# A change to a kernel

A Trainium2 kernel in Tile for eight cores. Each change is traced through the code before it is run; then its result is given, and at the end why.

## The reference

~~~python
import numpy as np
import jax
import jax.numpy as jnp
def _softmax(x, axis=-1):
    return jax.nn.softmax(x, axis=axis)
def _gelu(x):
    return jax.nn.gelu(x, approximate=True)
def _silu(x):
    return jax.nn.silu(x)
def _sigmoid(x):
    return jax.nn.sigmoid(x)
def _layernorm(x, axis=-1, eps=1e-05):
    m = jnp.mean(x, axis=axis, keepdims=True)
    v = jnp.var(x, axis=axis, keepdims=True)
    return (x - m) / jnp.sqrt(v + eps)
def _scatter_add(tgt, idx, src, axis=0):
    return tgt.at[idx].add(src)
def _segment_sum(src, seg, n):
    return jax.ops.segment_sum(src, seg, n)
kernel_name = 'mk_rec_standalone_d1_rec_r8_cd14e1'
def setup_float32(seed: int=0):
    np.random.seed(seed)
    _w = jnp.asarray
    def _rec_inputs():
        import jax
        import jax.numpy as jnp
        _rk = jax.random.key(0)
        r_F = -7.10856e-05 + 0.999911 * jax.random.normal(jax.random.fold_in(_rk, 1), (2048, 64, 128), jnp.float32)
        return r_F
    r_F = _rec_inputs()
    def _L0_rec_setup():
        import jax, jax.numpy as jnp
        import numpy as np
        B, NF, D = (1024, 64, 128)
        key = jax.random.key(0)
        k1, k2, k3, k4 = jax.random.split(key, 4)
        F = jax.random.normal(k1, (B, NF, D), dtype=jnp.float32)
        W = jax.random.normal(k2, (NF, NF, D), dtype=jnp.float32) * 0.05
        K_w = jax.random.normal(k3, (D, D), dtype=jnp.float32) * (1.0 / np.sqrt(D))
        Q_w = jax.random.normal(k4, (D, D), dtype=jnp.float32) * (1.0 / np.sqrt(D))
        return {'F': F, 'W': W, 'K_w': K_w, 'Q_w': Q_w}
    _L0_rec_all = _L0_rec_setup()
    _L0_rec_in = {k: v for k, v in _L0_rec_all.items() if k in ('W', 'K_w', 'Q_w')}
    del _L0_rec_all
    return {'r_F': r_F, 'L0_rec_W': _L0_rec_in['W'], 'L0_rec_K_w': _L0_rec_in['K_w'], 'L0_rec_Q_w': _L0_rec_in['Q_w']}
def reference_float32(r_F, L0_rec_W, L0_rec_K_w, L0_rec_Q_w):
    import jax
    import jax.numpy as jnp
    def _L0_rec_ref(F, W, K_w, Q_w):
        import jax, jax.numpy as jnp
        import numpy as np
        B, NF, D = (1024, 64, 128)
        Kf = jnp.einsum('bjd,ed->bje', F, K_w)
        S = jnp.einsum('bid,bjd->bij', F, Kf)
        out = jnp.einsum('bij,ijd->bid', S, W)
        out = out + jnp.einsum('bid,ed->bie', F, Q_w)
        return out
    y = _L0_rec_ref(r_F, L0_rec_W, L0_rec_K_w, L0_rec_Q_w)
    return y
_drawn_inputs = setup_float32
def setup_float32(seed=0):
    import zlib
    import numpy as np
    out = dict(_drawn_inputs(seed))
    spreads = {}
    factors = {}
    for name, (base, spread) in spreads.items():
        noise = np.random.default_rng([zlib.crc32(name.encode()), seed]).standard_normal(out[name].shape)
        drawn = base * np.exp(spread * noise) if base else spread * noise
        out[name] = jnp.asarray(drawn.astype(out[name].dtype))
    for name, factor in factors.items():
        out[name] = (out[name] * factor).astype(out[name].dtype)
    return out
def setup_inputs():
    return {k: jnp.asarray(v).astype(jnp.bfloat16) for k, v in setup_float32(0).items()}
def reference(**inputs):
    out = reference_float32(**{k: v.astype(jnp.float32) for k, v in inputs.items()})
    return jax.tree.map(lambda v: v.astype(jnp.bfloat16), out)
~~~

## The kernel

This version passes the check below.

~~~python
import contextlib
import numpy as np
from concourse import mybir
import concourse.bass as bass
from concourse.kernels.custom_comms.operand import get_peer_info
from concourse.libnrt import PhysicalAddress
from concourse.replica_groups import logical_to_physical_core_id
from concourse.masks import make_identity
BF = mybir.dt.bfloat16
F32 = mybir.dt.float32
ET = mybir.EngineType
NF, D = 64, 128
ROUNDS = [16] + [32] * 8 + [16]
NE = 3
NR = len(ROUNDS)
EARLY = sum(ROUNDS[:NE])
RU = 6
FBUFS = 2
FIRST = [(0, 0, 0), (0, 1, 0), (0, 0, 1), (0, 0, 2), (0, 2, 0), (0, 0, 4), (0, 1, 1), (0, 1, 4), (0, 2, 1),
         (0, 3, 0), (0, 2, 4), (0, 3, 1), (0, 3, 4), (1, 0, 0), (1, 1, 0)]
UNITS = [(r, slice(t, t + 8)) for r, nb in enumerate(ROUNDS) for t in range(0, nb // 2, 8)]
def ranks(r):
    return range(8) if r < NE else range(4, 8) if r == NR - 1 else range(1, 8)
def groups(r, k=0):
    return [(1, 2), (2, 4), (4, 8)] if r == k == 0 else [(1, 4), (4, 8)] if r < 2 else [(max(1, ranks(r)[0]), 8)]
def pieces(r, ts):
    cuts = [0, 2, 4, 6, 8] if r == 0 else [0, 2, 4, 8] if r == 1 and ts.start == 0 else [0, 4, 8] if r < 3 else [0, 8]
    return [slice(ts.start + a, ts.start + b) for a, b in zip(cuts, cuts[1:])]
def input_shard_spec():
    return {}
def diag(ap, step, n):
    l = [list(x) for x in ap.ap]
    return bass.AP(ap.tensor, ap.offset, l[:2] + [[step, n]] + l[2:])
def rank_pa(arm, rank):
    logical = arm.logical - arm.logical % 8 + rank
    phys = logical_to_physical_core_id(logical, arm.node_id_4)
    return PhysicalAddress.from_phys(phys, node_id=arm.node_id_4)
def batch0(rank, r):
    if r < NE:
        return 8 * sum(ROUNDS[:r]) + rank * ROUNDS[r]
    if r == NR - 1:
        return 8 * EARLY + (rank - 4) * ROUNDS[r]
    return 8 * EARLY + 4 * ROUNDS[-1] + 7 * sum(ROUNDS[NE:r]) + (rank - 1) * ROUNDS[r]
def rows(x, b0, nb):
    return x[b0:b0 + nb].rearrange("b (h t) d -> (b h) t d", t=nb // 2)
def kernel(tc, ins, outs):
    nc = tc.nc
    F, W, Kw, Qw = ins["r_F"], ins["L0_rec_W"], ins["L0_rec_K_w"], ins["L0_rec_Q_w"]
    out = outs[0]
    with contextlib.ExitStack() as es:
        E = es.enter_context
        const = E(tc.sbuf_pool(name="const", bufs=1))
        opool = E(tc.sbuf_pool(name="opool", bufs=1))
        work = E(tc.sbuf_pool(name="work", bufs=1))
        loads = E(tc.sbuf_pool(name="loads", bufs=1))
        rpool = E(tc.sbuf_pool(name="rpool", bufs=1))
        psum = E(tc.psum_pool(name="psum", bufs=1))
        osb = [opool.tile([128, nb // 2, D], BF, name=f"o{r}") for r, nb in enumerate(ROUNDS)]
        recv = [rpool.tile([128, 7, 8, D], BF, name=f"recv{k}") for k in range(RU)]
        wt = [const.tile([128, 16, D], BF, name=f"wt{k}") for k in range(2)]
        wsh = [const.tile([128, 2, D], BF, name=f"wsh{k}") for k in range(2)]
        ksb = const.tile([128, D], BF, name="ksb")
        qsb = const.tile([128, D], BF, name="qsb")
        qT = const.tile([128, D], BF, name="qT")
        ident = const.tile([128, 128], BF, name="ident")
        warm = const.tile([128, 512], BF, name="warm")
        scr = const.tile([128, 8], BF, name="scr")
        fts = {}
        def f_tile(r):
            T = ROUNDS[r] // 2
            bufs = 1 if T == 8 else FBUFS
            fts[r] = loads.tile([128, T, D], BF, name=f"f{T}", tag=f"f{T}", bufs=bufs)
        n_first = sum(1 for nb in ROUNDS[:NE] if nb == 16)
        for r in range(NE + 1):
            f_tile(r)
        pid = nc.scalar.partition_id()
        lsem = [tc.alloc_semaphore(f"ld{k}") for k in range(2)]
        def load_f(r):
            f_tile(r)
            n = ROUNDS[r]
            with tc.tile_critical(name=f"load{r}", done={(lsem[r % 2], 16): [fts[r]]}):
                nc.scalar.dma_start(
                    out=fts[r][:], in_=rows(F[bass.ds(pid * n + batch0(0, r), n)], 0, n),
                    cond=(pid != 0), cond_hint=True).then_inc(lsem[r % 2], 16)
        E(tc.manual_schedule())
        NU = len(UNITS)
        NC = NU - RU
        NP = sum(len(groups(u[0], k)) for u in UNITS[:RU] for k in range(len(pieces(*u))))
        cc = E(tc.collective(replica_groups=[list(range(8))], shared_outs=[x[:] for x in recv] + [x[:] for x in wt],
                             sems=NP + RU + 3, alternate_barrier_sems=True))
        it = iter(cc.sems)
        rs = [[[next(it) for _ in groups(u[0], k)] for k in range(len(pieces(*u)))] for u in UNITS[:RU]]
        for u in range(RU, NU):
            rs.append([[rs[u - RU][-1][-1]]])
        cs = [next(it) for _ in range(RU)] * 2
        wsem = [next(it) for _ in range(2)]
        done = next(it)
        nc.gpsimd.dma_start(out=ksb[:], in_=Kw[:, :])
        make_identity(nc, ident[:])
        nc.vector.memset(warm[:], 0.0)
        nc.gpsimd.dma_start(out=qsb[:], in_=Qw[:, :])
        nc.scalar.copy(scr[:], warm[:, 0:8])
        st = {nb: [const.tile([128, 32, 128], BF, name=f"st{nb}_{k}") for k in range(nb // 16)] for nb in (16, 32)}
        nc.vector.memset(st[16][0][:], 0.0)
        nc.gpsimd.memset(st[32][0][:], 0.0)
        def after(x, y):
            tc.add_manual_dep(x.ins, y.ins.name, mybir.DependencyInfo(
                mybir.DependencyClass.Sync, mybir.DependencyReason.DATA))
        for arm in tc.SwitchCoreId([ET.SP], n=128):
            me = arm.logical % 8
            f0, f1 = (rows(F, batch0(me, r), ROUNDS[r]) for r in range(2))
            for h in range(2):
                nc.sync.dma_start(out=fts[0][:, h * 4:h * 4 + 4], in_=f0[:, h * 4:h * 4 + 4])
            for k in range(2):
                for h in range(2):
                    i0 = h * 32 + (me // 2) * 8 + k * 4 + (me % 2) * 2
                    last_shard = nc.sync.dma_start(out=wsh[k][h * 64:h * 64 + 64],
                                                   in_=W[i0:i0 + 2].rearrange("i j d -> j i d"))
                nc.sync.dma_start(out=fts[1][:, k * 8:k * 8 + 8], in_=f1[:, k * 8:k * 8 + 8])
        for k in range(2):
            inc = cc.remote_dma_broadcast_einops(wt[k][:].rearrange("p (r u) d -> p r (u d)", r=8),
                                                 wsh[k][:].rearrange("p u d -> p (u d)"),
                                                 remote_sem=wsem[k], repeat="R p f -> S p R f", local_sem=done)
            cc.wait_inc(wsem[k], inc, acquire=[wt[k][:]])
        nc.gpsimd.memset(st[32][1][:], 0.0)
        def evac(e, o, i):
            return nc.vector.tensor_copy(o, i) if e == 0 else nc.scalar.copy(o, i)
        pw = psum.tile([128, 512], F32, name="pw", tag="o1")
        def filler(n):
            for _ in range(n):
                nc.tensor.matmul(pw[:, 0:128], warm[:, 0:128], warm[:, 0:128], start=True, stop=True)
        ctx, left = {}, {}
        def begin(r):
            nb = ROUNDS[r]
            c = dict(nb=nb, T=nb // 2, nih=128 // nb, A=64 // nb, g={})
            c["ft"] = work.tile([128, nb, 64], BF, name="ft", tag="ft", bufs=3)
            c["ftc"] = c["ft"][:].rearrange("d b i -> d (b i)")
            c["ftf"] = c["ft"][:].rearrange("d b (h t) -> d (b h) t", t=c["T"])
            c["S"] = st[nb][r % len(st[nb])]
            ctx[r] = c
        def TR(r, k, tag=None):
            c = ctx[r]
            if r == 0:
                for h in range(2):
                    p = psum.tile([128, 4, 128], BF, name="pft", tag=f"{('ft', 's')[h]}{k}")
                    for t in range(2):
                        nc.tensor.transpose(p[:, t, :], fts[r][:, k * 4 + h * 2 + t, :], ident[:])
                    t0 = k * 4 + h * 2
                    evac(h, c["ftf"][:, :, t0:t0 + 2].rearrange("d p t -> d t p"), p[:, 0:2])
                return
            p = psum.tile([128, 4, 128], BF, name="pft", tag=tag or f"ft{k % 2}")
            for t in range(4):
                nc.tensor.transpose(p[:, t, :], fts[r][:, k * 4 + t, :], ident[:])
            evac(k % 2, c["ftf"][:, :, k * 4:k * 4 + 4].rearrange("d p t -> d t p"), p[:])
        def G(r, ch, tag=None):
            c = ctx[r]
            c["g"][ch] = g = work.tile([128, 512], BF, name="g", tag=f"g{ch % 2}", bufs=2)
            n = 256 if r == 0 else 512
            for h in range(512 // n):
                pg = psum.tile([128, n], F32, name="pg", tag=f"{('g', 'ft')[ch]}{h}" if r == 0 else tag or f"g{ch % 2}")
                b = ch * 512 + h * n
                nc.tensor.matmul(pg[:], ksb[:], c["ftc"][:, b:b + n], start=True, stop=True)
                evac(ch % 2 if r else h, g[:, h * n:(h + 1) * n], pg[:])
        def SS(r, ch, tag=None):
            c = ctx[r]
            A, T, nih, e, g = c["A"], c["T"], c["nih"], ch % 2, c["g"][ch]
            ps = psum.tile([128, 4, 128], F32, name="ps", tag=tag or f"s{e}")
            for q in range(4):
                b = ch * 512 + q * 128
                nc.tensor.matmul(ps[:, q, :], c["ftc"][:, b:b + 128], g[:, q * 128:q * 128 + 128],
                                 start=(q == 0), stop=(q == 3))
            n = T // (2 if r == 0 else 1)
            for t0 in range(0, T, n):
                for bp in range(2):
                    for ihp in range(2):
                        hs = slice(ihp * 64, ihp * 64 + 64)
                        c0 = bp * 64 + ihp * 32
                        src = ps[bp * 64:bp * 64 + 64, :, c0:c0 + 32].rearrange(
                            "p q (a t) -> p q a t", a=A)[:, :, :, t0:t0 + n]
                        b0 = ch * 8 + bp
                        base = c["S"][hs, t0 * A:(t0 + n) * A:A].rearrange("p t (b h) -> p h b t", h=nih)[
                            :, ihp * A, b0:ch * 8 + 8:2]
                        evac(e, diag(base, 128 + 1, A), src)
        def O(r, k, hs=None):
            c = ctx[r]
            A, T, S = c["A"], c["T"], c["S"]
            n = 2 if r == 0 or (r, k) == (1, 0) else 4
            for h in hs or range(4 // n):
                po = psum.tile([128, n, 128], F32, name="po", tag=f"o{(k + h + (n == 2 and r)) % 2}")
                t0 = k * 4 + h * n
                for t in range(n):
                    for a in range(A):
                        x = a * T + t0 + t
                        nc.tensor.matmul(po[:, t, :], S[:, (t0 + t) * A + a, :],
                                         wt[(x >> 2) & 1][:, (x >> 3) * 4 + (x & 3), :],
                                         start=(t == 0 and a == 0), stop=False)
                for t in range(n):
                    nc.tensor.matmul(po[:, t, :], c["ftf"][:, :, t0 + t], qT[:], start=False, stop=(t == n - 1))
                left[r, k, h] = evac(1 if (r, k) == (0, 1) else (k + h) % 2, osb[r][:, t0:t0 + n, :], po[:])
        def C(r):
            return ROUNDS[r] // 8
        def run(items):
            for x in items:
                x[0](*x[1:])
        def load(r):
            if NE < r < NR:
                load_f(r)
        def load_next(r):
            for arm in tc.SwitchCoreId([ET.SP], n=128):
                me = arm.logical % 8
                if me in ranks(r):
                    src = rows(F, batch0(me, r), ROUNDS[r])
                    for k in range(2):
                        ld = nc.sync.dma_start(out=fts[r][:, k * 8:k * 8 + 8], in_=src[:, k * 8:k * 8 + 8])
                        after(ld, left[r - 2, k, 0] if me else last_shard)
        def q_transpose():
            pq = psum.tile([128, 128], BF, name="pq", tag="g0")
            nc.tensor.transpose(pq[:], qsb[:], ident[:])
            nc.vector.tensor_copy(qT[:], pq[:])
        run([(filler, 18), (begin, 0), (TR, 0, 0), (TR, 0, 1), (filler, 6),
             (G, 0, 0), (G, 0, 1), (filler, 4), (SS, 0, 0), (SS, 0, 1),
             (q_transpose,), (filler, 2), (begin, 1), (TR, 1, 0), (TR, 1, 1), (O, 0, 0),
             (TR, 1, 2, "g0"), (TR, 1, 3, "g1"), (O, 0, 1, [0]), (load_next, 2),
             (G, 1, 0, "ft0"), (G, 1, 1, "ft1"), (G, 1, 2), (G, 1, 3),
             (SS, 1, 0), (SS, 1, 1), (O, 0, 1, [1]), (SS, 1, 2, "ft0"), (SS, 1, 3, "ft1"),
             (begin, 2), (TR, 2, 0, "g0"), (TR, 2, 1, "g1"), (O, 1, 0), (TR, 2, 2), (TR, 2, 3), (O, 1, 1), (load_next, 3),
             (G, 2, 0), (G, 2, 1), (O, 1, 2), (SS, 2, 0), (SS, 2, 1), (G, 2, 2), (G, 2, 3), (O, 1, 3),
             (SS, 2, 2), (SS, 2, 3), (load, 4), (begin, 3), (TR, 3, 0), (TR, 3, 1), (O, 2, 0), (TR, 3, 2), (TR, 3, 3),
             (O, 2, 1), (G, 3, 0), (G, 3, 1), (begin, 4), (O, 2, 2), (SS, 3, 0), (SS, 3, 1), (G, 3, 2), (G, 3, 3),
             (TR, 4, 0), (TR, 4, 1), (O, 2, 3), (SS, 3, 2), (SS, 3, 3), (TR, 4, 2), (TR, 4, 3), (load, 5)])
        def has(f, r, k):
            if r < NR and k < C(r):
                f(r, k)
        for r in range(3, NR):
            if r + 2 < NR:
                begin(r + 2)
            O(r, 0)
            has(G, r + 1, 0), has(G, r + 1, 1)
            O(r, 1)
            has(SS, r + 1, 0), has(SS, r + 1, 1), has(G, r + 1, 2), has(G, r + 1, 3)
            has(TR, r + 2, 0), has(TR, r + 2, 1)
            has(O, r, 2)
            has(SS, r + 1, 2), has(SS, r + 1, 3)
            has(TR, r + 2, 2), has(TR, r + 2, 3)
            has(O, r, 3)
            load(r + 3)
        SP = nc.sync
        def store(r, q0, q1, buf, ts):
            nb, T, n = ROUNDS[r], ROUNDS[r] // 2, q1 - q0
            b0 = batch0(q0, r)
            dst = out[b0:b0 + n * nb].rearrange("(q b) (h t) d -> q (b h) t d", q=n, t=T)
            dst = dst.rearrange("q p t d -> p q t d")[:, :, ts]
            SP.dma_start(out=dst.rearrange("p q t d -> p q (t d)"), in_=buf.rearrange("p q t d -> p q (t d)"))
        for arm in tc.SwitchCoreId([ET.Pool, ET.SP], n=128):
            me = arm.logical % 8
            if me == 0:
                peers = {q: (rank_pa(arm, q), get_peer_info(arm.pa, rank_pa(arm, q)).peer_dma_mask) for q in range(1, 8)}
                inc = [0] + [bin(get_peer_info(pa, arm.pa).peer_dma_mask).count("1") for pa, _ in peers.values()]
                cc.wait_entry_barrier(synchronizes=[x[:] for x in recv])
                def arrive(u):
                    r, ts = UNITS[u]
                    for k, p in enumerate(pieces(r, ts)):
                        for (q0, q1), sem in zip(groups(r, k), rs[u][k]):
                            cc.wait_inc(sem, sum(inc[q0:q1]), acquire=[
                                recv[u % RU][:, q0 - 1:q1 - 1, p.start - ts.start:p.stop - ts.start]])
                acks = 0
                for u in range(RU):
                    arrive(u)
                todo = {}
                for u, (r, ts) in enumerate(UNITS):
                    for k, p in enumerate(pieces(r, ts)):
                        for q0, q1 in ([(0, 1)] if r < NE else []) + groups(r, k):
                            todo[u, k, q0] = (q1, p)
                order = FIRST + [x for x in todo if x not in FIRST]
                for n, (u, k, q0) in enumerate(order):
                    r, ts = UNITS[u]
                    buf = recv[u % RU]
                    q1, p = todo[u, k, q0]
                    step = max(1, 8 // (p.stop - p.start))
                    for q in range(q0, q1, step):
                        e = min(q + step, q1)
                        src = buf[:, q - 1:e - 1, p.start - ts.start:p.stop - ts.start] if q else osb[r][:, p].unsqueeze(1)
                        store(r, q, e, src, p)
                    if u in [x[0] for x in order[n + 1:]]:
                        continue
                    if u < NC:
                        for q in ranks(UNITS[u + RU][0]):
                            if q:
                                pa, m = peers[q]
                                cc.remote_sem_update(cs[u], pid=pa.pnc, routing_id=pa.rid,
                                                     dma_engine_mask=m & -m, release=[buf[:]], local_sem=done)
                                acks += 1
                        arrive(u + RU)
                cc.wait_inc(done, acks + 2 * nc.gpsimd.remote_dma_broadcast_local_sem_inc, block_collective=True)
            else:
                dst = rank_pa(arm, 0)
                m = get_peer_info(arm.pa, dst).peer_dma_mask
                for u, (r, ts) in enumerate(UNITS):
                    if me not in ranks(r):
                        continue
                    if u >= RU:
                        cc.wait_inc(cs[u - RU], 1, block_collective=True)
                    for k, p in enumerate(pieces(r, ts)):
                        sem = rs[u][k][[q0 <= me < q1 for q0, q1 in groups(r, k)].index(True)]
                        cc.remote_dma(recv[u % RU][:, me - 1, p.start - ts.start:p.stop - ts.start], osb[r][:, p],
                                      remote_sem=sem, pid=dst.pnc, routing_id=dst.rid, dma_engine_mask=m)
                cc.wait_inc(done, 2 * nc.gpsimd.remote_dma_broadcast_local_sem_inc, block_collective=True)
~~~

## The check

Each version is built for the chip and then run in the instruction-level simulator with its race detector on. The run must end, and the outputs must be finite and agree with the reference within bounds. A version can fail by a data race, a semaphore race, a deadlock, NaN or inf, wrong values, a read of memory that it has not written, or a refusal by the build. The simulator fills memory that was never written with NaN and refuses most reads of bytes that still belong to an earlier tile. Tile gives a tile its slot at its first write; tiles of one tag take their slots in the order in which the code first writes them, while other ready work may be reordered; a deadlock over slots is found when the kernel is built. The race detector takes semaphore waits and drains, with what follows from them, as order. Queue order serves between TensorE's matmuls and transposes, except in the row-tile case below; on another engine it does not order a compute instruction's write after an earlier compute instruction's read, whatever the distance. It also counts as data races, when nothing orders them, two engines on one PSUM bank and 32-partition quadrant, reads included; two matmuls from different row tiles of one tiling mode into one bank and quadrant; and two Pool instructions in which different Q7 cores both read or both write the same 16 partitions, the cores being counted from each operand's start partition. A wait on an engine's compute instruction covers its earlier compute instructions. Most reads of SBUF or PSUM bytes last written under another tensor's name are refused, padding included.

## Change 1, to the kernel above

~~~diff
--- before.py
+++ after.py
@@ -11,16 +11,17 @@
 ET = mybir.EngineType
 NF, D = 64, 128
 ROUNDS = [16] + [32] * 8 + [16]
-NE = 3
+NE = 2
 NR = len(ROUNDS)
 EARLY = sum(ROUNDS[:NE])
 RU = 6
 FBUFS = 2
+LAST = 2
 FIRST = [(0, 0, 0), (0, 1, 0), (0, 0, 1), (0, 0, 2), (0, 2, 0), (0, 0, 4), (0, 1, 1), (0, 1, 4), (0, 2, 1),
          (0, 3, 0), (0, 2, 4), (0, 3, 1), (0, 3, 4), (1, 0, 0), (1, 1, 0)]
 UNITS = [(r, slice(t, t + 8)) for r, nb in enumerate(ROUNDS) for t in range(0, nb // 2, 8)]
 def ranks(r):
-    return range(8) if r < NE else range(4, 8) if r == NR - 1 else range(1, 8)
+    return range(8) if r < NE else range(LAST, 8) if r == NR - 1 else range(1, 8)
 def groups(r, k=0):
     return [(1, 2), (2, 4), (4, 8)] if r == k == 0 else [(1, 4), (4, 8)] if r < 2 else [(max(1, ranks(r)[0]), 8)]
 def pieces(r, ts):
@@ -39,8 +40,8 @@
     if r < NE:
         return 8 * sum(ROUNDS[:r]) + rank * ROUNDS[r]
     if r == NR - 1:
-        return 8 * EARLY + (rank - 4) * ROUNDS[r]
-    return 8 * EARLY + 4 * ROUNDS[-1] + 7 * sum(ROUNDS[NE:r]) + (rank - 1) * ROUNDS[r]
+        return 8 * EARLY + (rank - LAST) * ROUNDS[r]
+    return 8 * EARLY + (8 - LAST) * ROUNDS[-1] + 7 * sum(ROUNDS[NE:r]) + (rank - 1) * ROUNDS[r]
 def rows(x, b0, nb):
     return x[b0:b0 + nb].rearrange("b (h t) d -> (b h) t d", t=nb // 2)
 def kernel(tc, ins, outs):
@@ -71,7 +72,7 @@
             bufs = 1 if T == 8 else FBUFS
             fts[r] = loads.tile([128, T, D], BF, name=f"f{T}", tag=f"f{T}", bufs=bufs)
         n_first = sum(1 for nb in ROUNDS[:NE] if nb == 16)
-        for r in range(NE + 1):
+        for r in range(4):
             f_tile(r)
         pid = nc.scalar.partition_id()
         lsem = [tc.alloc_semaphore(f"ld{k}") for k in range(2)]
@@ -203,7 +204,7 @@
             for x in items:
                 x[0](*x[1:])
         def load(r):
-            if NE < r < NR:
+            if r < NR:
                 load_f(r)
         def load_next(r):
             for arm in tc.SwitchCoreId([ET.SP], n=128):
@@ -212,7 +213,7 @@
                     src = rows(F, batch0(me, r), ROUNDS[r])
                     for k in range(2):
                         ld = nc.sync.dma_start(out=fts[r][:, k * 8:k * 8 + 8], in_=src[:, k * 8:k * 8 + 8])
-                        after(ld, left[r - 2, k, 0] if me else last_shard)
+                        after(ld, left[r - 2, k, 0])
         def q_transpose():
             pq = psum.tile([128, 128], BF, name="pq", tag="g0")
             nc.tensor.transpose(pq[:], qsb[:], ident[:])
~~~

### Trace

1. The diff, hunk by hunk.
 - `NE = 3` to `2`: touches `EARLY`, `ranks`, `batch0`, rank 0's store list and `n_first`.
 - `LAST = 2`, `range(LAST, 8)`: the last round has six ranks instead of four. This touches `groups(9)`, acks and `cs`.
 - `batch0`: offsets become `rank - LAST` and `(8 - LAST) * ROUNDS[-1]`.
 - `for r in range(4)`: `f_tile` calls, tags `f8` and `f16`.
 - `load`: the condition loses `NE < r`.
 - `load_next`: the manual dependency is now always on `left[r - 2, k, 0]`.

2. Batch coverage. `EARLY` = 16 + 32 = 48, so rounds 0 and 1 cover 8 * 48 = 384 batches. The last round starts at 384 and takes 6 * 16 = 96, up to 480. Rounds 2 to 8 take 7 rounds * 7 ranks * 32 = 1568, ending at 2048.
 - First trip: round 2, rank 1 begins at 480.
 - Middle: round 5, rank 1 begins at 480 + 7 * 96 = 1152.
 - Last: round 8, rank 7 begins at 480 + 7 * 192 + 192 = 2016 and ends at 2048.
 There is neither overlap nor gap.

3. `load_f(9)` uses `pid * 16 + batch0(0, 9)`, where `batch0(0, 9)` = 384 - 32 = 352. Rank 1 loads 368 to 383, which it need not have but which is in bounds. Rank 2 loads from 384. Rank 0 is held out by `cond=(pid != 0)`. Middle rounds have `batch0(0, r)` = 448 or more. All addresses are legal.

4. Units and semaphores. UNITS has 1 + 16 + 1 = 18 entries, so NC = 12. `groups` for r < 2 does not depend on NE, and rounds 2 and 3 still give one group (1, 8); NP and the allocation are unchanged. For u = 17, `groups(9)` is [(2, 8)], the wait is `sum(inc[2:8])`, and the senders are `me in ranks(9)`, 2 to 7. The two sets match.

5. Can a credit be missed? At u = 11 rank 0 updates `cs[11]` for q in 2..7, and exactly these reach `cc.wait_inc(cs[u - RU], 1, ...)` at u = 17. Rank 1 skips by `continue`. `acks` counts 11 * 7 + 6 = 83 against 81 earlier, and the final wait on `done` uses the same variable. The data semaphore of unit 17 is that of unit 11; the later increments come only after the `cs[11]` credit, which follows `arrive(11)` on the queue that waited. This closes by the credit itself.

6. Stores. `todo` gains `(0, 1)` only for r < 2; units 3 and 4 lose it. FIRST names only units 0 and 1, with q0 = 0, 1, 2, 4, all of which still exist: unit 1 has pieces [0, 2, 4, 8] and keys (1, 0, 0) and (1, 1, 0). In round 9 the reads `buf[:, q - 1:e - 1]` start at index 1, where rank 2 writes. Index 0 is not read for that unit.

7. `range(4)` equals the old `NE + 1` = 4, so the tiles created up front are the same: fts[0] on `f8`, fts[1] to fts[3] on `f16`, which has `FBUFS` = 2 slots. `load` is called with 4, 5 and then r + 3 from 6 upward, so dropping `NE < r` changes nothing. `load_next(2)` uses `left[0, 0, 0]` and `left[0, 1, 0]`; both `(O, 0, 0)` and `(O, 0, 1, [0])` precede it in the list. `last_shard` merely becomes unused.

8. Who writes fts[2] on rank 0? The only writer is in `load_next`:
 `if me in ranks(r):`
 With NE = 2, `ranks(2)` is `range(1, 8)`, so rank 0's arm issues nothing. Earlier `ranks(2)` was `range(8)`, and rank 0 had its own load, the one ordered on `last_shard`.

9. Does rank 0 nevertheless read it? `TR(2, k)` executes
 `nc.tensor.transpose(p[:, t, :], fts[r][:, k * 4 + t, :], ident[:])`
 with no test of rank; the compute list lies outside any SwitchCoreId. All eight cores therefore read 128 partitions by 16 * 128 bf16 of fts[2].

10. Might those bytes hold old finite data? The `f16` slots take first writes in order: fts[1], then fts[2], then fts[3]. With two buffers, fts[1] has one and fts[2] the other; fts[3] takes that of fts[1]. Rank 0's rounds 3 and later were never loaded in the old version either, yet each slot had already been filled on rank 0 by fts[1] or fts[2], with finite values. Now only the slot of fts[1] is ever written on rank 0, by the sync loads `fts[1][:, k * 8:k * 8 + 8]`. The second slot has no writer there: no memset, and `load_f` is conditional on `pid != 0`. Only if fts[2] were given the slot of fts[1] again, after its last transpose, would the data be finite; the free-slot choice is not printed, but the untouched slot is available.

11. Does the result reach an output? Rank 0 stores `osb` only for r < 2, and later rounds rewrite the diagonal blocks of `S`, so DRAM would be unaffected. The read is still a TensorE operand read of unwritten SBUF, filled with NaN, and it goes on into PSUM on that core.

12. Space and PSUM tags are unchanged; no new operand appears, and the removed rank-0 dependency had protected only the removed load. The arithmetic, credits and stores hold. The one fault found is on core 0: `TR(2, 0)` is expected to read an `f16` slot that nothing wrote there, on every schedule once fts[2] has its own slot. The first report is expected to name the read of unwritten memory; the same event might instead be named as NaN. A pass would need that slot to be shared with fts[1].

Verdict before the run: it reads memory that it has not written, or goes out of bounds (chance of passing: 13 in 100).

### Result

The version produced NaN or inf.

~~~text
concourse.bass_interp.WorkerFailure: Worker process crashed during simulation: 1 (exit code 1)
Worker 1 raised bass_rust.NonfiniteError: pft_1641 has 65536 nan elements, 100%
~~~

## Trying a fix

Steps 8 to 10 found it: `pft_1641`'s 65536 NaN elements are one whole 128 by 4 by 128 `TR` tile. That worker 1 ran rank 0 is likely, not printed. The second `f16` slot needs finite bytes there; loading in `load_next(2)` leaves stores and work shares alone.

~~~diff
--- before.py
+++ after.py
@@ -210,5 +210,5 @@
             for arm in tc.SwitchCoreId([ET.SP], n=128):
                 me = arm.logical % 8
-                if me in ranks(r):
+                if me in ranks(r) or r == 2:
                     src = rows(F, batch0(me, r), ROUNDS[r])
                     for k in range(2):
~~~

Rank 0 now fills all 16 columns of fts[2] from batches 448 to 479, which are in bounds, so both `f16` slots are finite there before rounds 2 and later read them. No store, credit or tile is added. The new risk is rank 0's dependency on `left[0, k, 0]`, the form the other arms already use. A second fault could remain if worker 1 means rank 1, or in the six-rank last round, whose counts match on paper. Chance of passing: 86 in 100.

The patched version passed the check.

The run confirms that rank 0 passes once its `fts[2]` is written; the messages do not name the rank of worker 1, but the patch changes only rank 0's arm, and rank 0 sends none of its `fts` or `osb` tiles, so the NaN tile was rank 0's. The patched version was not run on a chip. The patch cures the unwritten read and gives up part of the change: rank 0 again loads 32 batches in round 2, though it stores none of their results. A memset of that tile on rank 0, not tried, is another place.

## Why change 1 failed

The simulator fills memory that was never written with NaN, a rule of the check, and the reads in `TR` have no rank test. Before the change `ranks(2)` was `range(8)`, so rank 0's own load of round 2 filled its tile, and later rounds there computed on old, finite slot contents.

On a chip only the checker objects: rank 0 stores its own `osb` only for `r < NE` and sends none of it, so the stale values reach no output (not run).

The trace in hindsight. The forecast was right about the failure and its cause, but not about the report: the verdict and step 12 expected a read of unwritten memory to be named, and the run named NaN. Steps 8 to 10 decided it. Checked: batches 384, 480 and 2048, 18 units, `NC` = 12, acks 83 against 81. One reason in step 5 is false, though its conclusion stands: in this kernel a `cc.wait_inc` without `block_collective=True` executes nothing, so in `arrive(11)` no queue waited. The stores that read the acquired buffer wait for the count, and the credit follows those reads through `release=[buf[:]]`. The result bears on the doubt of step 10, that `fts[2]` might share the slot of `fts[1]`: a tile at 100% NaN speaks against it. It also settles step 12, where NaN was left as the other possible report. Step 10 rested in part on a slot choice that is not printed. The patched version keeps the six-rank last round and passed, which agrees with the counts of steps 2 to 6.

To carry over. When a change takes a rank out of a round's load, check whether that rank still computes on the tile, and whether anything else ever wrote that slot on that rank.
